# A change to a kernel

A Trainium2 kernel in raw Bass. Each change is traced through the code before it is run; then its result is given, and at the end why.

## The inputs

From the reference program:

~~~python
kernel_name = 'mk_macaron_d1_jaxref_r8_9120e1'
_drawn_inputs = setup_inputs
def setup_inputs(seed: int=0):
    np.random.seed(seed)
    _w = jnp.asarray
    def _L0_attn_setup():
        import jax, jax.numpy as jnp
        import numpy as np
        import math
        NUM_HEADS = 16
        ROPE_BASE = 10000.0
        def _rope_cos_sin(seq_len, head_dim, dtype):
            half = head_dim // 2
            inv_freq = 1.0 / ROPE_BASE ** (jnp.arange(0, head_dim, 2, dtype=jnp.float32) / head_dim)
            t = jnp.arange(seq_len, dtype=jnp.float32)
            freqs = jnp.einsum('i,j->ij', t, inv_freq)
            cos = jnp.cos(freqs).astype(dtype)[None, None]
            sin = jnp.sin(freqs).astype(dtype)[None, None]
            return (cos, sin)
        def _apply_rope(x, cos, sin):
            half = x.shape[-1] // 2
            x1, x2 = (x[..., :half], x[..., half:])
            return jnp.concatenate([x1 * cos - x2 * sin, x2 * cos + x1 * sin], axis=-1)
        key = jax.random.key(seed)
        ks = jax.random.split(key, 5)
        B, S, H = (2, 256, 256)
        scale = 1.0 / math.sqrt(H)
        return {'hidden_states': jax.random.normal(ks[0], (B, S, H), dtype=jnp.float32), 'Wq': jax.random.normal(ks[1], (H, H), dtype=jnp.float32) * scale, 'Wk': jax.random.normal(ks[2], (H, H), dtype=jnp.float32) * scale, 'Wv': jax.random.normal(ks[3], (H, H), dtype=jnp.float32) * scale, 'Wo': jax.random.normal(ks[4], (H, H), dtype=jnp.float32) * scale}
    _L0_attn_in = _L0_attn_setup()
    def _L0_ffn_setup():
        import jax, jax.numpy as jnp
        import numpy as np
        B, S, D = (2, 128, 256)
        E, F, TOP_K = (8, 176, 2)
        key = jax.random.key(seed)
        k1, k2, k3, k4, k5 = jax.random.split(key, 5)
        scale = 0.02
        return {'hidden_states': jax.random.normal(k1, (B, S, D), jnp.float32), 'gate_w': jax.random.normal(k2, (E, D), jnp.float32) * scale, 'w_gate': jax.random.normal(k3, (E, D, F), jnp.float32) * scale, 'w_up': jax.random.normal(k4, (E, D, F), jnp.float32) * scale, 'w_down': jax.random.normal(k5, (E, F, D), jnp.float32) * scale}
    _L0_ffn_in = _L0_ffn_setup()
    _d = {'L0_attn_hidden_states': _L0_attn_in['hidden_states'], 'L0_attn_Wq': _L0_attn_in['Wq'], 'L0_attn_Wk': _L0_attn_in['Wk'], 'L0_attn_Wv': _L0_attn_in['Wv'], 'L0_attn_Wo': _L0_attn_in['Wo'], 'L0_ffn_gate_w': _L0_ffn_in['gate_w'], 'L0_ffn_w_gate': _L0_ffn_in['w_gate'], 'L0_ffn_w_up': _L0_ffn_in['w_up'], 'L0_ffn_w_down': _L0_ffn_in['w_down']}
    _x0 = _d['L0_attn_hidden_states']
    _d['L0_attn_hidden_states'] = jax.random.normal(jax.random.fold_in(jax.random.key(seed), 1), (4, 1024, 256), dtype=_x0.dtype)
    del _x0
    return _d
def setup_inputs(seed=0):
    import zlib
    import numpy as np
    out = dict(_drawn_inputs(seed))
    spreads = {}
    factors = {'L0_ffn_gate_w': 6.682,
     'L0_ffn_w_gate': 5.861,
     'L0_ffn_w_up': 5.803,
     'L0_ffn_w_down': 5.792}
    for name, (base, spread) in spreads.items():
        noise = np.random.default_rng([zlib.crc32(name.encode()), seed]).standard_normal(out[name].shape)
        drawn = base * np.exp(spread * noise) if base else spread * noise
        out[name] = jnp.asarray(drawn.astype(out[name].dtype))
    for name, factor in factors.items():
        out[name] = (out[name] * factor).astype(out[name].dtype)
    return out
~~~

## The kernel

This version passes the check below. Parts that the changes do not touch are left out, as marked.

~~~python
from contextlib import ExitStack
import numpy as np
import concourse.bass as bass
from concourse import mybir
from concourse.alu_op_type import AluOpType as ALU
F32 = mybir.dt.float32
F32R = mybir.dt.float32r
BF16 = mybir.dt.bfloat16
I32 = mybir.dt.int32
U32 = mybir.dt.uint32
ACT = mybir.ActivationFunctionType
AX = mybir.AxisListType
P = 128
B, S, D = 4, 1024, 256
T = B * S
NT = T // P
TB = S // P
KD = D // P
E, F, TOPK = 8, 176, 2
FH = F // 2
SLOT_TILES = TOPK * NT + E - 1
EPS = 1e-5
NH, HD = 16, 16
HG = 4
NG = NH // HG
# ... lines 26 to 30 left out
CONST_AT = {}
# ... lines 32 to 34 left out
def constants():
    c = np.zeros((P, CONST_N), np.float32)
    def put(name, value):
        at, w = CONST_AT[name]
# ... lines 39 to 46 left out
    pos = (np.arange(NT)[None, :] % TB * P + p[:, None]).astype(np.float32)
# ... lines 48 to 50 left out
    put("sin", np.concatenate([-sin, sin], axis=2).reshape(P, -1))
    put("expert", np.repeat(np.arange(E), NT))
    put("full", np.tile(np.arange(NT) * P, E))
# ... lines 54 to 61 stand in the diff
    def inc(self, ins):
        ins.then_inc(self.sem, 1)
        self.n = self.n + 1
    def wait(self):
        self.eng.wait_ge(self.sem, self.n)
    def then_wait(self, ins):
        self.inc(ins)
        self.wait()
class Moments:
# ... lines 71 to 82 stand in the diff
        dve.tensor_scalar(self.variance[:, bass.ds(8 * i, 8)], self.mv[:, :, 1], EPS, None, ALU.add)
        dve.tensor_scalar(self.mean[:, bass.ds(8 * i, 8)], self.mv[:, :, 0], -1.0, None, ALU.mult)
def norm_factors(pool, own, minus_half, rstd, nmr, moments):
    own.then_wait(pool.memset(minus_half[:], -0.5))
    for i in range(NT // 8):
        eight = slice(8 * i, 8 * i + 8)
        own.then_wait(pool.tensor_tensor(rstd[:, eight], rstd[:, eight], minus_half[:], ALU.pow))
        pool.tensor_tensor(nmr[:, eight], nmr[:, eight], rstd[:, eight], ALU.mult).then_inc(moments, 1)
class Semaphores:
# ... lines 92 to 95 left out
    def new(self, name):
        self.taken.append(self.nc.alloc_semaphore(name=name))
        return self.taken[-1]
# ... lines 99 to 105 stand in the diff
            return ctx.enter_context(nc.sbuf_tensor(f"{tag}_{name}", shape, dt))
        def pb(name, shape, dt=F32):
            return ctx.enter_context(nc.psum_tensor(f"{tag}_{name}", shape, dt))
        def sem(name):
            return sems.new(f"{tag}_{name}")
# ... lines 111 to 123 left out
        stats = sb("stats", [P, 8, 6])
        mv = sb("mv", [P, 8, 2])
        minus_half = sb("minus_half", [P, 8])
# ... lines 127 to 129 left out
        after_lgT = carved[0]
        best = sb("best", [P, 4, 8])
        best_at = sb("best_at", [P, 4, 8], U32)
# ... lines 133 to 139 stand in the diff
        before_bf = sb("before_bf", [P, P], BF16)
        ones_bf = sb("ones_bf", [P, P], BF16)
        totals = sb("totals", [P, E, NT])
# ... lines 143 to 181 left out
        yb = carve(P, 8, TOPK, D)
# ... lines 183 to 197 left out
        stats_own, moments = sem("stats_own"), sem("moments")
# ... lines 199 to 214 left out
        y_in = [sem(f"y_in{i}") for i in range(8)]
        mixed, mix_own = sem("mixed"), sem("mix_own")
# ... lines 217 to 223 left out
        def is_tile(j):
            return not isinstance(j, int) or 0 <= j < SLOT_TILES
# ... lines 226 to 228 left out
        def _(sp):
            for e in range(E):
                if e >= 2:
                    sp.wait_ge(w_parts, 2 * (e - 1))
                sp.dma_start(gu_raw[:, e % 2, :, 0:F], gu_src(w_gate, e)).then_inc(gu_in[e % 2], 16)
                sp.dma_start(gu_raw[:, e % 2, :, F:2 * F], gu_src(w_up, e)).then_inc(gu_in[e % 2], 16)
# ... lines 235 to 248 stand in the diff
                                 x_sb[:, 8 * q:8 * q + 8, :]).then_inc(out_stored, 16)
                sp.wait_ge(out_stored, 64)
        @block.gpsimd
        def _(pool):
            own = Own(pool, w_own)
            norm_factors(pool, own, minus_half, rstd, nmr, moments)
            for e in range(E):
                pool.wait_ge(gu_in[e % 2], 32 * (e // 2 + 1))
                own.then_wait(pool.tensor_copy(gu_hi[:, e, :, :], gu_raw[:, e % 2, :, :]))
# ... lines 258 to 260 left out
                own.then_wait(pool.tensor_copy(dn_hi[:, e, :, :], dn_raw[:, e % 2, :, :]))
# ... lines 262 to 277 left out
            def step(j, u, token, pair):
                if token is not None:
                    wait(pool, xT_ready, j + 2)
                    gather((u + 5) % 4, token)
                if pair is not None:
                    scatter(j - 2, (u - 2) % 4, pair)
            def fixed_step(j):
                step(j, j % 4, token_i[:, j + 5:j + 6] if is_tile(j + 5) else None, pair_i[:, j - 2:j - 1] if is_tile(j - 2) else None)
# ... lines 286 to 288 left out
        def _(dve):
            dve.sem_inc(mixed, 8)
            own = Own(dve, dve_own)
# ... lines 292 to 302 stand in the diff
                dve.wait_ge(index_ready, t + 1)
                ins = dve.tensor_copy(choice[:, :, bass.ds(t, 1)].rearrange("p c a -> p (c a)"), best_at[:, u % 4, 0:TOPK])
                if last:
# ... lines 306 to 347 left out
            own.inc(dve.tensor_copy(before_bf[:], cst("before")))
# ... lines 349 to 367 left out
            begun = work[:, 0:E * NT].rearrange("p (e t) -> p e t", e=E)
# ... lines 369 to 391 left out
            own.then_wait(dve.tensor_scalar(flat, flat, -1.0, None, ALU.add))
            number = expert_f[:, :, 7]
            for k in range(6, -1, -1):
                own.then_wait(dve.scalar_tensor_tensor(packed_f[:, k % 2, :], number, 8.0, expert_f[:, :, k], ALU.mult, ALU.add))
# ... lines 396 to 398 left out
            tiles = cst("count")[:, 0:SLOT_TILES].unsqueeze(1).to_broadcast([P, 4, SLOT_TILES])
            for i in range(0, TOPK * NT // 16):
                for u in range(4):
                    four = bass.ds(16 * i + 4 * u, 4)
                    at = at_tile[:, u % 2, :, :]
                    dve.wait_ge(one_hot_used, 4 * i + u + 1)
                    dve.tensor_tensor(at, tiles, slot_j[:, four].unsqueeze(2).to_broadcast([P, 4, SLOT_TILES]), ALU.is_equal).then_inc(in_tile, 1)
                    dve.tensor_tensor(at_row[:, u % 2, :, :], rows, slot_p[:, four].unsqueeze(2).to_broadcast([P, 4, P]), ALU.is_equal)
                    dve.wait_ge(in_tile, 4 * i + u + 1)
                    dve.tensor_tensor(at, at, cst("pair1")[:, four].unsqueeze(2).to_broadcast([P, 4, SLOT_TILES]), ALU.mult).then_inc(one_hot_ready, 1)
# ... lines 409 to 411 left out
            own.then_wait(dve.tensor_copy(owner[:], ps_owner))
            own.then_wait(dve.tensor_scalar(empty[:], owner[:], 0.0, EMPTY, ALU.is_equal, ALU.mult))
            own.then_wait(dve.scalar_tensor_tensor(pair_i[:], owner[:], -1.0, empty[:], ALU.add, ALU.add))
            dve.tensor_scalar(token_i[:], pair_i[:], 1, None, ALU.logical_shift_right).then_inc(slots_ready, 1)
            def x_low(j, b):
                dve.wait_ge(xhi_ready, j + 1)
                wait(dve, gu_ready, j - 1)
                dve.tensor_tensor(xT_lo[:, b, :, :], ps_xT[b][:], xT_hi[:, b, :, :].bitcast(F32), ALU.subtract).then_inc(xlo_ready, 1)
            def h_product(j, b):
                dve.wait_ge(sg_ready, j + 1)
                wait(dve, hT_ready, j - 1)
                dve.tensor_tensor(h[:, b, :], ps_gu[b][:, F:2 * F], sg[:, b, :], ALU.mult).then_inc(h_ready, 1)
# ... lines 424 to 427 left out
            def steps(j, u):
# ... lines 429 to 431 left out
                if is_tile(j - 1):
                    h_low(j - 1, 1 - b)
                if is_tile(j + 2):
                    x_low(j + 2, b)
            x_low(0, 0)
            x_low(1, 1)
            expert_steps(dve, steps)
# ... lines 439 to 469 stand in the diff
                if u == 0:
                    act.wait_ge(moments, t // 8 + 1)
                wait(act, xn_stored[u], (t - u) * 2)
                wait(act, xn_turned, t - 7)
                act.activation(xn[:, u, :], x_sb[:, t, :], ACT.Identity, bias=nmr[:, bass.ds(t, 1)], scale=rstd[:, bass.ds(t, 1)]).then_inc(xn_ready, 1)
            def store(t, u):
                act.wait_ge(xn_ready, t + 1)
                act.dma_start(xn_dram[bass.ds(t * P, P), :], xn[:, u, :]).then_inc(xn_stored[u], 16)
            def turn_copy(i, u):
# ... lines 479 to 481 left out
                act.activation(xnT[:, u // 4, :, P * (u % 4):P * (u % 4) + P], ps_turn[u % 4], ACT.Copy).then_inc(xnT_even, 1)
# ... lines 483 to 500 left out
            def x_high(j, b):
                act.wait_ge(xT_ready, j + 1)
                wait(act, gu_ready, j - 1)
                act.activation(xT_hi[:, b, :, :], ps_xT[b][:], ACT.Copy).then_inc(xhi_ready, 1)
            def y_copy(j, u):
                act.wait_ge(y_ready, j + 1)
                wait(act, scattered[u], (j - u) * 4)
                act.activation(y_sb[:, u, :], ps_y[u % 2][:], ACT.Copy).then_inc(y_out, 1)
# ... lines 509 to 512 left out
            def h_high(j, b):
                act.wait_ge(hT_ready, j + 1)
                wait(act, y_ready, j - 1)
                act.activation(hT_hi[:, b, :, :], ps_hT[b], ACT.Copy).then_inc(hhi_ready, 1)
# ... lines 517 to 530 left out
        def _(pe):
# ... lines 532 to 538 left out
            def logits(q, b):
# ... lines 540 to 542 left out
                for k in range(KD):
                    mm = pe.matmul(ps_lgT[b], gate_sb[:, k, :], xnT[:, b, k, :], start=(k == 0), stop=(k == KD - 1))
                mm.then_inc(lgT_ready, 1)
# ... lines 546 to 552 stand in the diff
            def route(i, u):
                q, b = 2 * i + u // 4 - 1, 1 - u // 4
                turn(i, u)
                if u % 4 == 3 and not known(q, -1):
                    logits(q, b)
                if u % 4 == 1 and not known(q, -1, 0):
# ... lines 559 to 572 left out
            pe.sem_inc(one_hot_used, 2)
# ... lines 574 to 584 left out
            def turn_x(j, u):
                b = u % 2
                pe.wait_ge(gathered[u], (j - u) * 4 + 16)
                wait(pe, xlo_ready, j - 1)
                for k in range(KD):
                    mm = pe.transpose(ps_xT[b][:, k, :], xg[:, u, k * P:(k + 1) * P], ident)
                mm.then_inc(xT_ready, 1)
# ... lines 592 to 633 left out
            def eight(i, n=8):
                e = experts(i) + [None, None]
                for u in range(n):
                    steps(8 * i + u, u % 4, (e[u + 2], e[u]))
            for i in range(SLOT_TILES // 8):
                eight(i)
            eight(SLOT_TILES // 8, SLOT_TILES % 8 + 2)
def known(n, *values):
    return isinstance(n, int) and n in values
# ... lines 643 to 648 stand in the diff
          for half in range(2) for j in range(4 * half + 4) for pair in range(2)]
N1, N2, NV = len(UNITS1), len(UNITS2), len(UNITS2) // 2
CUTS = [n for n, (half, j, _, _, _) in enumerate(UNITS2) if j >= 4 * half]
# ... lines 652 to 654 left out
MAX_ROW = len(TERMS) * HD
ROWS = MAX_ROW + 2
RING = 4
def first_pass_schedule():
    times = [nq + (V_SHARE * UNITS2[s - LAG][3] if s % 2 and s >= LAG else 0) for s, (_, _, _, nq, _) in enumerate(UNITS2)]
    done, total, all_keys = sum(times[:MAX_STEP]), sum(times), sum(n for _, _, _, n in UNITS1)
    at = all_keys * (1 - done / total)
# ... lines 662 to 692 left out
class Stacks:
    def __init__(self, ctx, nc, sems, qk_dram):
        def sb(name, shape):
            return ctx.enter_context(nc.sbuf_tensor(f"st_{name}", shape, BF16))
        self.qk_dram = qk_dram
        self.q = [sb(f"q{i}", [ROWS, HG, S]) for i in range(RING)]
        self.k = [sb(f"k{i}", [ROWS, HG, S]) for i in range(RING)]
        self.zeros, self.ones = sb("zeros", [HG * TB, P]), sb("ones", [HG * TB, P])
# ... lines 701 to 706 stand in the diff
    def row(self, stack, part):
        return stack[MAX_ROW + part:MAX_ROW + part + 1, :, :].rearrange("o h (i s) -> o (h i) s", s=P)
# ... lines 709 to 725 stand in the diff
            return ctx.enter_context(nc.sbuf_tensor(f"p_{name}", shape, dt))
        def pb(name, shape, dt=F32):
            return ctx.enter_context(nc.psum_tensor(f"p_{name}", shape, dt))
# ... lines 729 to 744 stand in the diff
        ps_v = [pb(f"ps_v{i}", [P, D]) for i in range(2)]
        ps_rT = [pb(f"ps_rT{i}", [P, 2 * KD, P]) for i in range(2)]
        pool_own, moments = sem("pool_own"), sem("moments")
        xn_ready, xT_ready, xhi_ready, xlo_ready = sem("xn_ready"), sem("xT_ready"), sem("xhi_ready"), sem("xlo_ready")
# ... lines 749 to 791 stand in the diff
            def add(t, b):
                pool.wait_ge(angled, t + 1)
                wait(pool, rT_ready, t - 1)
                pool.tensor_tensor(roped[:, b, :].rearrange("p (a j h) -> p a h j", j=HD, h=HG),
# ... lines 796 to 805 stand in the diff
            def x_low(t, b):
                dve.wait_ge(xhi_ready, t + 1)
                wait(dve, qkv_ready, t - 1)
                dve.tensor_tensor(xT_lo[:, b, :, :], ps_xT[b][:], xT_hi[:, b, :, :].bitcast(F32), ALU.subtract).then_inc(xlo_ready, 1)
            def turn_angles(t, b):
# ... lines 811 to 814 left out
                sin = cst("sin").rearrange("p (t d) -> p t d", d=HD)[:, bass.ds(t, 1), :].to_broadcast(halves)
                x = ps_qk[b][:].rearrange("p (h d) -> p h d", d=HD)
                dve.tensor_tensor(by_cos[:, b, :].rearrange("p (h d) -> p h d", d=HD), x, cos, ALU.mult)
                y = by_sin[:, b, :].rearrange("p (h d) -> p h d", d=HD)
                dve.tensor_tensor(y[:, :, 0:HD // 2], x[:, :, HD // 2:HD], sin[:, :, 0:HD // 2], ALU.mult)
                dve.tensor_tensor(y[:, :, HD // 2:HD], x[:, :, 0:HD // 2], sin[:, :, HD // 2:HD], ALU.mult).then_inc(angled, 1)
            def rest(t, u):
# ... lines 822 to 840 stand in the diff
                act.wait_ge(xT_ready, t + 1)
                wait(act, qkv_ready, t - 1)
                act.activation(xT_hi[:, b, :, :], ps_xT[b][:], ACT.Copy).then_inc(xhi_ready, 1)
            def v_copy(t, b):
                act.wait_ge(qkv_ready, t + 1)
                act.activation(v_sb[:, bass.ds(t // TB, 1), :, bass.ds(t % TB, 1), :].rearrange("p b g t d -> p (b t) g d"),
# ... lines 847 to 854 stand in the diff
                act.activation(beside(rT_mid, u), rT_rest[:, u % 2, :, :], ACT.Copy).then_inc(rmid_ready, 1)
            def step(t, u):
                b = u % 2
                if is_tile(t + 2):
                    normalise(t + 2, b)
                if is_tile(t + 1):
                    x_high(t + 1, 1 - b)
# ... lines 862 to 875 stand in the diff
            ident = cst("ident")
            def turn_x(t, b):
                pe.wait_ge(xn_ready, t + 1)
                wait(pe, xlo_ready, t - 1)
                for k in range(KD):
                    mm = pe.transpose(ps_xT[b][:, k, :], xn[:, b, k * P:(k + 1) * P], ident)
                mm.then_inc(xT_ready, 1)
# ... lines 883 to 899 left out
            def step(t, u):
                b = u % 2
                if is_tile(t + 1):
                    turn_x(t + 1, 1 - b)
                if is_tile(t):
# ... lines 905 to 911 stand in the diff
    with Semaphores(nc) as sems, ctx:
        def sb(name, shape, dt=F32):
            return ctx.enter_context(nc.sbuf_tensor(f"a_{name}", shape, dt))
        def pb(name, shape, dt=F32):
            return ctx.enter_context(nc.psum_tensor(f"a_{name}", shape, dt))
        def sem(name):
            return sems.new(f"a_{name}")
# ... lines 919 to 931 left out
        max_in = [sem(f"max_in{i}") for i in range(RING)]
# ... lines 933 to 971 left out
        def _(sp):
            def send_max(g, b):
                sp.wait_ge(max_row_ready, g + 1)
                for part in range(2):
                    sp.dma_start(stacks.row(q_st[b], part), max_row[:, part, :]).then_inc(max_in[b], 16)
            send_max(0, 0)
            def group(g, b):
                if not (isinstance(g, int) and g > NGR - RING):
                    wait(sp, scored, N2 * g)
# ... lines 981 to 985 left out
        def _(pool):
            def copy_v(g, b):
                wait(pool, pv_done, NV * (g - 1))
                pool.tensor_copy(v_st[b % 2][:, :, :, 0:HD],
                                 v_sb[:].rearrange("p b g t d -> p (b g) t d")[:, bass.ds(g, 1), :, :]
                                 .rearrange("p o t (h d) -> p (o t) h d", d=HD)).then_inc(v_copied, 1)
            copy_v(0, 0)
            zero = pool.to_reg(0.0)
            def group(g, b):
# ... lines 995 to 1001 stand in the diff
                        copy_v(g + 1, (b + 1) % 2)
            groups(pool, group)
        @block.vector
        def _(dve):
            def read_unit(b, r, n, bank):
                h, i, k0, nk = UNITS1[r]
# ... lines 1008 to 1014 stand in the diff
                    dve.tensor_tensor_reduce(unused[:, bank, 0:nk], ps, cst("mask")[:, HALF - nk:HALF], 1.0, NEG, ALU.add, ALU.max, at).then_inc(taken, 1)
                else:
                    dve.tensor_reduce(at, ps, AX.X, ALU.max).then_inc(taken, 1)
                if r == N1 - 1:
                    dve.wait_ge(taken, n + 1)
                    late = max_a[:, b % 2, :, TB // 2:TB]
                    dve.tensor_tensor(late, late, max_b[:, b % 2, :, :], ALU.max).then_inc(max_ready, 1)
            def rows_of_max(g, n, bank):
                dve.wait_ge(passed, n + 1)
                turned = ps_m[bank][0:HG * TB, 0:P]
                dve.tensor_scalar(max_row[:, 0, :], turned, -1.0, None, ALU.mult).then_inc(max_high, 1)
                dve.wait_ge(max_high, g + 1)
                dve.scalar_tensor_tensor(max_row[:, 1, :], turned, -1.0, max_row[:, 0, :], ALU.mult, ALU.subtract).then_inc(taken, 1)
                dve.wait_ge(taken, n + 1)
                dve.sem_inc(max_row_ready, 1)
            def divide(g, half, n, bank):
# ... lines 1031 to 1033 left out
                dve.reciprocal(recip[:, half, :, :], sums[:, :, :, HD]).then_inc(recip_ready, 1)
                dve.wait_ge(recip_ready, 2 * g + half + 1)
                to = v_sb[:].rearrange("p b g t d -> p (b g) t d")[:, bass.ds(g, 1), 4 * half:4 * half + 4, :]
                to = to.rearrange("p o t (h d) -> p (o t) h d", d=HD)
                dve.tensor_tensor(to, sums[:, :, :, 0:HD], recip[:, half, :, :].unsqueeze(3).to_broadcast([P, 4, HG, HD]), ALU.mult).then_inc(taken, 1)
            for b in range(2):
                dve.memset(v_st[b][:, :, :, HD:HD + 1], 1.0)
                dve.memset(v_st[b][:, :, :, HD + 1:2 * HD], 0.0).then_inc(padded, 1)
# ... lines 1042 to 1076 left out
        def _(pe):
# ... lines 1078 to 1090 left out
            def second_unit(g, b, s):
                half, j, q0, nq, pair = UNITS2[s]
# ... lines 1093 to 1128 left out
            def group(g, b):
                def pass_on(step):
                    for kind, ahead, r, n, bank in step:
                        to = (b + ahead) % RING
# ... lines 1133 to 1159 left out
def output_phase(nc, cst, x_sb, variance, mean, v_sb, wo_hi, wo_lo, out):
    ctx = ExitStack()
    with Semaphores(nc) as sems, ctx:
        def sb(name, shape, dt=F32):
            return ctx.enter_context(nc.sbuf_tensor(f"o_{name}", shape, dt))
        def pb(name, shape, dt=F32):
            return ctx.enter_context(nc.psum_tensor(f"o_{name}", shape, dt))
        def sem(name):
            return sems.new(f"o_{name}")
# ... lines 1169 to 1171 left out
        stats = sb("stats", [P, 8, 6])
        mv = sb("mv", [P, 8, 2])
        stats_own = sem("stats_own")
# ... lines 1175 to 1180 left out
        def tiles(eng, step):
            for t in range(8):
                step(t, t % 4)
            for i in range(2, NT // 4 - 1):
                for u in range(4):
                    step(4 * i + u, u)
            for t in range(NT - 4, NT + 1):
                step(t, t % 4)
        def is_tile(t):
            return not isinstance(t, int) or 0 <= t < NT
# ... lines 1191 to 1197 left out
        def _(pe):
# ... lines 1199 to 1214 left out
            def step(t, u):
                if is_tile(t + 2):
                    turn(t + 2, (u + 2) % 4)
                if is_tile(t - 1):
                    product(t - 1, (u - 1) % 4)
# ... lines 1220 to 1223 left out
        def _(act):
# ... lines 1225 to 1233 left out
            def step(t, u):
                if is_tile(t + 3):
                    fetch(t + 3, (u + 3) % 4)
                if is_tile(t):
                    high(t, u)
# ... lines 1239 to 1242 left out
        def _(dve):
# ... lines 1244 to 1247 left out
            def add(t, b):
                dve.wait_ge(o_ready, t + 1)
                dve.tensor_tensor(x_sb[:, t, :], ps_o[b][:], x_sb[:, t, :], ALU.add).then_inc(summed, 1)
            moments_of = Moments(dve, stats_own, stats, mv, x_sb, variance, mean)
            def step(i, u):
                t = 8 * i + u
                if is_tile(t):
                    low(t, u % 4)
                if is_tile(t - 2):
                    add(t - 2, u % 2)
                if is_tile(t - 3):
                    dve.wait_ge(summed, t - 2)
                    moments_of.tile(t - 3, (u - 3) % 8)
                    if u == 2:
                        moments_of.eight(i - 1)
# ... lines 1263 to 1269 left out
def setup_phase(nc, consts, x, gate_w, wq, wk, wv, wo, const_sb, x_sb, gate_sb, qkv_hi, qkv_lo, wo_hi, wo_lo, variance, mean):
    ctx = ExitStack()
    with ctx:
# ... lines 1273 to 1278 left out
        stats = ctx.enter_context(nc.sbuf_tensor("s_stats", [P, 8, 6], F32))
        mv = ctx.enter_context(nc.sbuf_tensor("s_mv", [P, 8, 2], F32))
        x_in = [ctx.enter_context(nc.semaphore(f"s_x_in{q}")) for q in range(4)]
        stats_own = ctx.enter_context(nc.semaphore("s_stats_own"))
# ... lines 1283 to 1286 left out
        def cst(name):
            at, w = CONST_AT[name]
# ... lines 1289 to 1303 left out
        def _(act):
            for q in range(1, 4):
                load_x(act, q)
            for m in range(4):
                act.wait_ge(turned, m + 2)
                act.activation(parts(m)[0].rearrange("p k (c o) -> p k c o", c=2), ps[m][:], ACT.Copy).then_inc(hi_done, 1)
# ... lines 1310 to 1323 left out
        def _(dve):
            moments_of = Moments(dve, stats_own, stats, mv, x_sb, variance, mean)
            for q in range(4):
                dve.wait_ge(x_in[q], 16)
                for u in range(8):
                    moments_of.tile(8 * q + u, u)
# ... lines 1330 to 1337 left out
def program(nc, consts, x, gate_w, w_gate, w_up, w_down, wq, wk, wv, wo, out, phases=("ffn1", "attn", "ffn2")):
    ctx = ExitStack()
    with ctx:
        def sb(name, shape, dt=F32):
            return ctx.enter_context(nc.sbuf_tensor(name, shape, dt))
# ... lines 1343 to 1345 left out
        gate_sb = sb("gate_sb", [P, KD, E])
        qkv_hi, qkv_lo = (sb(f"qkv_{p}", [P, KD, 3 * D], F32R) for p in ("hi", "lo"))
        wo_hi, wo_lo = (sb(f"wo_{p}", [P, KD, D], F32R) for p in ("hi", "lo"))
        xn_dram = nc.dram_tensor("xn_dram", [T, D], F32, kind="Internal").ap()
        y_dram = nc.dram_tensor("y_dram", [T * TOPK, D], F32, kind="Internal").ap()
        qk_dram = nc.dram_tensor("qk_dram", [3, B, 2 * KD, P, S], BF16, kind="Internal").ap()
        def cst(name):
            at, w = CONST_AT[name]
            return const_sb[:, at:at + w]
        v_sb = sb("v_sb", [P, B, NG, TB, HG * HD])
# ... lines 1356 to 1373 stand in the diff
    import concourse.bacc as bacc
    from concourse.bass_utils import run_bass_kernel_spmd
    nc = bacc.Bacc("TRN2", target_bir_lowering=False, num_devices=1)
# ... lines 1377 to 1382 left out
~~~

## The check

Each version is built for the chip and then run in the instruction-level simulator with its race detector on. The run must end, and the outputs must be finite and agree with the reference within bounds. A version can fail by a data race, a semaphore race, a deadlock, NaN or inf, wrong values, a read of memory that it has not written, or a refusal by the build. The simulator fills memory that was never written with NaN and refuses most reads of bytes that still belong to an earlier tile. The race detector takes semaphore waits and drains, with what follows from them, as order. Queue order serves between TensorE's matmuls and transposes, except in the row-tile case below; on another engine it does not order a compute instruction's write after an earlier compute instruction's read, whatever the distance. It also counts as data races, when nothing orders them, two engines on one PSUM bank and 32-partition quadrant, reads included; two matmuls from different row tiles of one tiling mode into one bank and quadrant; and two Pool instructions in which different Q7 cores both read or both write the same 16 partitions, the cores being counted from each operand's start partition. A wait on an engine's compute instruction covers its earlier compute instructions. Most reads of SBUF or PSUM bytes last written under another tensor's name are refused, padding included.

## Change 1, to the kernel above

~~~diff
--- before.py
+++ after.py
@@ -54,8 +54,6 @@
     put("count", np.arange(128))
     put("pair1", TOPK * (P * np.arange(NT)[None, None, :] + p[:, None, None]) + np.arange(TOPK)[None, :, None] + 1)
     return c
-def alone(eng):
-    eng.nop(nofuse=True)
 class Own:
     def __init__(self, eng, sem):
         self.eng, self.sem, self.n = eng, sem, 0
@@ -71,12 +69,19 @@
     def __init__(self, dve, sem, stats, mv, x_sb, variance, mean):
         self.dve, self.sem, self.stats, self.mv, self.x_sb, self.variance, self.mean = dve, sem, stats, mv, x_sb, variance, mean
     def tile(self, t, u):
-        alone(self.dve)
         self.dve.bn_stats(self.stats[:, u, :], self.x_sb[:, t, :]).then_inc(self.sem, 1)
+    def four(self, i, var_ready):
+        dve = self.dve
+        dve.wait_ge(self.sem, 8 * i + 4)
+        at = 4 * (i % 2)
+        for u in range(4):
+            dve.bn_aggr(self.mv[:, at + u, :], self.stats[:, at + u, :]).then_inc(self.sem, 1)
+        dve.wait_ge(self.sem, 8 * i + 8)
+        dve.tensor_scalar(self.variance[:, 4 * i:4 * i + 4], self.mv[:, at:at + 4, 1], EPS, None, ALU.add)
+        dve.tensor_scalar(self.mean[:, 4 * i:4 * i + 4], self.mv[:, at:at + 4, 0], -1.0, None, ALU.mult).then_inc(var_ready, 1)
     def eight(self, i):
         dve = self.dve
         dve.wait_ge(self.sem, 16 * i + 8)
-        alone(dve)
         for u in range(8):
             dve.bn_aggr(self.mv[:, u, :], self.stats[:, u, :]).then_inc(self.sem, 1)
         dve.wait_ge(self.sem, 16 * i + 16)
@@ -99,7 +104,7 @@
     def __exit__(self, *_):
         self.nc.clear_and_free_semaphores(self.taken)
         self.nc.all_engine_barrier()
-def ffn_phase(nc, tag, cst, x_sb, rstd, nmr, gate_sb, w_gate, w_up, w_down, xn_dram, y_dram, spare, out):
+def ffn_phase(nc, tag, cst, x_sb, rstd, nmr, w_mix, gate_sb, w_gate, w_up, w_down, xn_dram, y_dram, spare, out):
     ctx = ExitStack()
     with Semaphores(nc) as sems, ctx:
         def sb(name, shape, dt=F32):
@@ -133,7 +138,6 @@
         gap = sb("gap", [P, NT])
         egap = sb("egap", [P, NT])
         den = sb("den", [P, NT])
-        w_mix = sb("w_mix", [P, TOPK, NT])
         choice = sb("choice", [P, TOPK, NT])
         hot = sb("hot", [P, TOPK, E, NT])
         hot_sum = sb("hot_sum", [P, E * NT], BF16)
@@ -235,14 +239,12 @@
                 sp.dma_start(dn_raw[:, e % 2, :, :], w_down[e, :, :].rearrange("(c p) d -> p c d", p=FH)).then_inc(dn_in[e % 2], 16)
             for q in range(4):
                 sp.wait_ge(scattered[q], 16 * len(range(q, SLOT_TILES, 4)))
-            for i in range(0, NT // 8):
-                for u in range(8):
-                    t = 8 * i + u
+            if out is not None:
+                for t in range(NT):
                     sp.wait_ge(mixed, t - 7 + 8)
-                    sp.dma_start(yb[:, u, :, :].rearrange("p c d -> p (c d)"),
-                                 y_dram[bass.ds(t * P * TOPK, P * TOPK), :].rearrange("(p c) d -> p (c d)", c=TOPK)
-                                 ).then_inc(y_in[u], 16)
-            if out is not None:
+                    sp.dma_start(yb[:, t % 8, :, :].rearrange("p c d -> p (c d)"),
+                                 y_dram[t * P * TOPK:(t + 1) * P * TOPK, :].rearrange("(p c) d -> p (c d)", c=TOPK)
+                                 ).then_inc(y_in[t % 8], 16)
                 for q in range(4):
                     sp.wait_ge(mixed, 8 + 8 * (q + 1))
                     sp.dma_start(out[q * 8 * P:(q + 1) * 8 * P, :].rearrange("(t p) d -> p t d", p=P),
@@ -292,11 +294,9 @@
             def take_max(i, u):
                 if u % 4 == 0:
                     dve.wait_ge(logits_done, 2 * i + u // 4 + 1)
-                    alone(dve)
                 dve.max(best[:, u % 4, :], ps_lg[u // 4][:, u % 4, :]).then_inc(best_ready, 1)
             def take_index(t, u):
                 dve.wait_ge(best_ready, t + 1)
-                alone(dve)
                 dve.max_index(best_at[:, u % 4, :], best[:, u % 4, :], ps_lg[u // 4][:, u % 4, :]).then_inc(index_ready, 1)
                 dve.tensor_tensor(gap[:, bass.ds(t, 1)], best[:, u % 4, 1:2], best[:, u % 4, 0:1], ALU.subtract)
             def keep_index(t, u, last=False):
@@ -439,31 +439,17 @@
             def mix(t, u, c):
                 dve.scalar_tensor_tensor(x_sb[:, t, :], yb[:, u, c, :], w_mix[:, c, bass.ds(t, 1)], x_sb[:, t, :],
                                          ALU.mult, ALU.add).then_inc(mixed if c else mix_own, 1)
-            def mix_step(i, u):
-                t = 8 * i + u
+            def mix_step(t, u):
                 dve.wait_ge(y_in[u], 2 * (t - u) + 16)
                 mix(t, u, 0)
-                if not known(t, 0):
+                if t > 0:
                     dve.wait_ge(mix_own, t)
                     mix(t - 1, (u - 1) % 8, 1)
-                if out is None and not known(t, 0, 1):
-                    dve.wait_ge(mixed, 8 + t - 1)
-                    moments_of.tile(t - 2, (u - 2) % 8)
-                    if u == 1:
-                        moments_of.eight(i - 1)
-            moments_of = Moments(dve, stats_own, stats, mv, x_sb, rstd, nmr)
-            for u in range(8):
-                mix_step(0, u)
-            for i in range(1, NT // 8):
-                for u in range(8):
-                    mix_step(i, u)
-            dve.wait_ge(mix_own, NT)
-            mix(NT - 1, 7, 1)
-            if out is None:
-                for t in (NT - 2, NT - 1):
-                    dve.wait_ge(mixed, 8 + t + 1)
-                    moments_of.tile(t, t % 8)
-                moments_of.eight(NT // 8 - 1)
+            if out is not None:
+                for t in range(NT):
+                    mix_step(t, t % 8)
+                dve.wait_ge(mix_own, NT)
+                mix(NT - 1, 7, 1)
         @block.scalar
         def _(act):
             def normalise(t, u):
@@ -546,7 +532,6 @@
             def turn_logits(q, b):
                 pe.wait_ge(lgT_out, q + 1)
                 wait(pe, index_ready, 4 * (q - 1))
-                alone(pe)
                 for u in range(4):
                     mm = pe.transpose(ps_lg[b][:, u, :], lgT[:, b, P * u:P * u + P], ident[0:E, 0:E])
                 mm.then_inc(logits_done, 1)
@@ -643,6 +628,9 @@
 def wait(eng, semaphore, value):
     if not isinstance(value, int) or value > 0:
         eng.wait_ge(semaphore, value)
+YB = 4
+RTS = 3
+AHEAD = 8
 UNITS1 = [(h, i, k0, n) for h in range(HG) for i in range(TB)
           for k0, n in ([(0, P * (i + 1))] if i < TB // 2 else [(0, HALF), (HALF, P * (i + 1) - HALF)])]
 UNITS2 = [(half, j, max(HALF * half, P * j), HALF * (half + 1) - max(HALF * half, P * j), pair)
@@ -701,6 +689,7 @@
         self.filled = sems.new("st_filled")
         self.loaded = [sems.new(f"st_loaded{i}") for i in range(RING)]
         self.ones_in = [sems.new(f"st_ones_in{i}") for i in range(RING)]
+        self.stored = [sems.new(f"st_stored{u}") for u in range(RTS)]
     def fill(self, pool):
         pool.memset(self.zeros[:], 0.0).then_inc(self.filled, 1)
         pool.memset(self.ones[:], 1.0).then_inc(self.filled, 1)
@@ -709,17 +698,24 @@
     def load_ones(self, sp, b):
         for part in range(2):
             sp.dma_start(self.row(self.k[b], part), self.ones[:]).then_inc(self.ones_in[b], 16)
-    def load(self, sp, g, b):
+    def wait_stored(self, sp, batch):
+        for u in range(RTS):
+            sp.wait_ge(self.stored[u], 48 * len(range(u, TB // 2 * (batch + 1), RTS)))
+    def load(self, sp, g, b, which=range(8)):
+        issue = 0
         for qk, stack in ((0, self.q[b]), (1, self.k[b])):
             parts = self.qk_dram.rearrange("z b c (f r) s -> z (b c f) r s", f=2)[:, bass.ds((g // NG) * 2 * NG + g % NG + qk * NG, 1), :, :]
             parts = parts.rearrange("z o (j h) s -> (z o) j (h s)", j=HD)
             for first, n in RUNS:
                 part = TERMS[first][qk]
                 src = parts[part:part + 1].to_broadcast([n, HD, HG * S]) if qk == 0 else parts[part:part + n]
-                sp.dma_start(stack[HD * first:HD * (first + n), :, :].rearrange("p h s -> p (h s)"), src).then_inc(self.loaded[b], 16)
+                issue += 1
+                if issue - 1 in which:
+                    sp.dma_start(stack[HD * first:HD * (first + n), :, :].rearrange("p h s -> p (h s)"), src).then_inc(self.loaded[b], 16)
         for part in range(2):
-            sp.dma_start(self.row(self.q[b], part), self.zeros[:]).then_inc(self.loaded[b], 16)
-def projection_phase(nc, cst, x_sb, rstd, nmr, v_sb, qkv_hi, qkv_lo, qk_dram, stacks):
+            if issue + part in which:
+                sp.dma_start(self.row(self.q[b], part), self.zeros[:]).then_inc(self.loaded[b], 16)
+def projection_phase(nc, cst, x_sb, rstd, nmr, w_mix, y_dram, v_sb, qkv_hi, qkv_lo, qk_dram, stacks):
     ctx = ExitStack()
     with Semaphores(nc) as sems, ctx:
         def sb(name, shape, dt=F32):
@@ -729,16 +725,18 @@
         def sem(name):
             return sems.new(f"p_{name}")
         QK = 2 * D
-        minus_half = sb("minus_half", [P, 8])
+        minus_half = sb("minus_half", [P, 4])
+        yb = sb("yb", [P, YB, TOPK, D])
+        stats, mv = sb("stats", [P, 8, 6]), sb("mv", [P, 8, 2])
         xn = sb("xn", [P, 2, D])
         xT_hi = sb("xT_hi", [P, 2, KD, P], F32R)
         xT_lo = sb("xT_lo", [P, 2, KD, P], F32R)
         by_cos = sb("by_cos", [P, 2, QK])
         by_sin = sb("by_sin", [P, 2, QK])
         roped = sb("roped", [P, 2, QK])
-        rT_hi = sb("rT_hi", [P, 4, 2 * KD, 2 * P], BF16)
-        rT_mid = sb("rT_mid", [P, 4, 2 * KD, 2 * P], BF16)
-        rT_lo = sb("rT_lo", [P, 4, 2 * KD, 2 * P], BF16)
+        rT_hi = sb("rT_hi", [P, RTS, 2 * KD, 2 * P], BF16)
+        rT_mid = sb("rT_mid", [P, RTS, 2 * KD, 2 * P], BF16)
+        rT_lo = sb("rT_lo", [P, RTS, 2 * KD, 2 * P], BF16)
         rT_rest = sb("rT_rest", [P, 2, 2 * KD, P])
         ps_xT = [pb(f"ps_xT{i}", [P, KD, P]) for i in range(2)]
         ps_qk = [pb(f"ps_qk{i}", [P, QK]) for i in range(2)]
@@ -749,43 +747,62 @@
         qkv_ready, v_out, angled, roped_ready = sem("qkv_ready"), sem("v_out"), sem("angled"), sem("roped_ready")
         rT_ready, rhi_ready, rest_ready, rmid_ready, rlo_ready = (
             sem("rT_ready"), sem("rhi_ready"), sem("rest_ready"), sem("rmid_ready"), sem("rlo_ready"))
-        stored = [sem(f"stored{i}") for i in range(4)]
+        stored = stacks.stored
+        y_in = [sem(f"y_in{i}") for i in range(YB)]
+        begun, mixed, stats_own, var_ready = sem("begun"), sem("mixed"), sem("stats_own"), sem("var_ready")
         block = ctx.enter_context(nc.Block())
         def tiles(eng, step):
-            for t in range(8):
-                step(t, t)
-            for i in range(1, NT // 8 - 1):
-                for u in range(8):
-                    step(8 * i + u, u)
-            for t in range(NT - 8, NT + 3):
+            for t in range(-AHEAD - 1, NT + 3):
                 step(t, t % 8)
         def is_tile(t):
             return not isinstance(t, int) or 0 <= t < NT
         def beside(rT, u):
-            return rT[:, u // 2, :, P * (u % 2):P * (u % 2) + P]
+            return rT[:, u // 2 % RTS, :, P * (u % 2):P * (u % 2) + P]
         @block.sync
         def _(sp):
-            for b in range(B):
-                for u in range(TB // 2):
-                    sp.wait_ge(rlo_ready, TB * b + 2 * u + 2)
-                    for part, rT in enumerate((rT_hi, rT_mid, rT_lo)):
-                        to = qk_dram[part, b, :, :, 2 * P * u:2 * P * (u + 1)]
-                        sp.dma_start(to.rearrange("c r s -> r c s"), rT[:, u, :, :]).then_inc(stored[u], 16)
-                if b < RING - 1:
-                    for u in range(TB // 2):
-                        sp.wait_ge(stored[u], 48 * (b + 1) + 16)
-                    if b == 0:
-                        sp.wait_ge(stacks.filled, 2)
-                        for i in range(RING):
-                            stacks.load_ones(sp, i)
-                    stacks.load(sp, b, b)
-            for u in range(TB // 2):
-                sp.wait_ge(stored[u], 48 * B + 16)
+            def load_y(t):
+                wait(sp, mixed, t - YB + 1)
+                sp.dma_start(yb[:, t % YB, :, :].rearrange("p c d -> p (c d)"),
+                             y_dram[t * P * TOPK:(t + 1) * P * TOPK, :].rearrange("(p c) d -> p (c d)", c=TOPK)).then_inc(y_in[t % YB], 16)
+            def store(pair):
+                b, u = pair // (TB // 2), pair % (TB // 2)
+                sp.wait_ge(rlo_ready, 2 * pair + 2)
+                for part, rT in enumerate((rT_hi, rT_mid, rT_lo)):
+                    to = qk_dram[part, b, :, :, 2 * P * u:2 * P * (u + 1)]
+                    sp.dma_start(to.rearrange("c r s -> r c s"), rT[:, pair % RTS, :, :]).then_inc(stored[pair % RTS], 16)
+            def load_stack(g, quarter):
+                if quarter == 0:
+                    stacks.wait_stored(sp, g // NG)
+                stacks.load(sp, g, g, range(2 * quarter, 2 * quarter + 2))
+            def step(t, u):
+                if is_tile(t + AHEAD + 3):
+                    load_y(t + AHEAD + 3)
+                if t >= 5 and t % 2 == 1:
+                    store((t - 5) // 2)
+                if t >= 12 and t % 2 == 0 and (t - 12) // 8 < RING - 1:
+                    load_stack((t - 12) // 8, (t - 12) % 8 // 2)
+            for t in range(2):
+                load_y(t)
+            sp.wait_ge(stacks.filled, 2)
+            for i in range(RING):
+                stacks.load_ones(sp, i)
+            tiles(sp, step)
+            store(NT // 2 - 1)
+            stacks.wait_stored(sp, B - 1)
         @block.gpsimd
         def _(pool):
             own = Own(pool, pool_own)
             stacks.fill(pool)
-            norm_factors(pool, own, minus_half, rstd, nmr, moments)
+            own.then_wait(pool.memset(minus_half[:], -0.5))
+            def mix_first(t):
+                pool.wait_ge(y_in[t % YB], 16 * (t // YB + 1))
+                pool.scalar_tensor_tensor(x_sb[:, t, :], yb[:, t % YB, 0, :], w_mix[:, 0, t:t + 1], x_sb[:, t, :],
+                                          ALU.mult, ALU.add).then_inc(begun, 1)
+            def norm_factors_of(i):
+                four = slice(4 * i, 4 * i + 4)
+                pool.wait_ge(var_ready, i + 1)
+                own.then_wait(pool.tensor_tensor(rstd[:, four], rstd[:, four], minus_half[:], ALU.pow))
+                pool.tensor_tensor(nmr[:, four], nmr[:, four], rstd[:, four], ALU.mult).then_inc(moments, 1)
             def r_low(t, u):
                 pool.wait_ge(rmid_ready, t + 1)
                 pool.tensor_tensor(beside(rT_lo, u), rT_rest[:, u % 2, :, :], beside(rT_mid, u), ALU.subtract).then_inc(rlo_ready, 1)
@@ -796,10 +813,14 @@
                                    by_cos[:, b, :].rearrange("p (a h j) -> p a h j", j=HD, h=HG),
                                    by_sin[:, b, :].rearrange("p (a h j) -> p a h j", j=HD, h=HG), ALU.add).then_inc(roped_ready, 1)
             def step(t, u):
+                if t % 4 == 1 and is_tile(t + 3):
+                    norm_factors_of((t + 3) // 4)
+                if is_tile(t + AHEAD + 1):
+                    mix_first(t + AHEAD + 1)
                 if is_tile(t):
                     add(t, u % 2)
                 if is_tile(t - 3):
-                    r_low(t - 3, (u - 3) % 8)
+                    r_low(t - 3, t - 3)
             tiles(pool, step)
         @block.vector
         def _(dve):
@@ -822,19 +843,32 @@
                 dve.wait_ge(rhi_ready, t + 1)
                 wait(dve, rlo_ready, t - 1)
                 dve.tensor_tensor(rT_rest[:, u % 2, :, :], ps_rT[u % 2][:], beside(rT_hi, u), ALU.subtract).then_inc(rest_ready, 1)
+            moments_of = Moments(dve, stats_own, stats, mv, x_sb, rstd, nmr)
+            def mix_second(t):
+                dve.wait_ge(begun, t + 1)
+                dve.scalar_tensor_tensor(x_sb[:, t, :], yb[:, t % YB, 1, :], w_mix[:, 1, t:t + 1], x_sb[:, t, :],
+                                         ALU.mult, ALU.add).then_inc(mixed, 1)
             def step(t, u):
-                if is_tile(t + 1):
+                if t >= 0 and is_tile(t + 1):
                     x_low(t + 1, (u + 1) % 2)
                 if is_tile(t):
                     turn_angles(t, u % 2)
+                if is_tile(t + AHEAD):
+                    mix_second(t + AHEAD)
                 if is_tile(t - 2):
-                    rest(t - 2, (u - 2) % 8)
-            x_low(0, 0)
+                    rest(t - 2, t - 2)
+                if is_tile(t + AHEAD - 1):
+                    dve.wait_ge(mixed, t + AHEAD)
+                    moments_of.tile(t + AHEAD - 1, (t + AHEAD - 1) % 8)
+                    if (t + AHEAD) % 4 == 0:
+                        moments_of.four((t + AHEAD) // 4 - 1, var_ready)
+                if t == -1:
+                    x_low(0, 0)
             tiles(dve, step)
         @block.scalar
         def _(act):
             def normalise(t, b):
-                act.wait_ge(moments, t // 8 + 1)
+                act.wait_ge(moments, t // 4 + 1)
                 wait(act, xT_ready, t - 1)
                 act.activation(xn[:, b, :], x_sb[:, t, :], ACT.Identity, bias=nmr[:, bass.ds(t, 1)], scale=rstd[:, bass.ds(t, 1)]).then_inc(xn_ready, 1)
             def x_high(t, b):
@@ -847,8 +881,8 @@
                                ps_v[b][:].rearrange("p (a g d) -> p a g d", a=1, g=NG), ACT.Copy).then_inc(v_out, 1)
             def r_high(t, u):
                 act.wait_ge(rT_ready, t + 1)
-                if u % 2 == 0:
-                    act.wait_ge(stored[u // 2], 6 * (t - u) + 16)
+                if t % 2 == 0 and t // 2 >= RTS:
+                    act.wait_ge(stored[t // 2 % RTS], 48 * (t // 2 // RTS))
                 act.activation(beside(rT_hi, u), ps_rT[u % 2][:], ACT.Copy).then_inc(rhi_ready, 1)
             def r_mid(t, u):
                 act.wait_ge(rest_ready, t + 1)
@@ -862,14 +896,9 @@
                 if is_tile(t):
                     v_copy(t, b)
                 if is_tile(t - 2):
-                    r_high(t - 2, (u - 2) % 8)
+                    r_high(t - 2, t - 2)
                 if is_tile(t - 3):
-                    r_mid(t - 3, (u - 3) % 8)
-            for u in range(4):
-                act.sem_inc(stored[u], 16)
-            normalise(0, 0)
-            normalise(1, 1)
-            x_high(0, 0)
+                    r_mid(t - 3, t - 3)
             tiles(act, step)
         @block.tensor
         def _(pe):
@@ -905,7 +934,6 @@
                     project(t, b)
                 if is_tile(t - 2):
                     turn_r(t - 2, b)
-            turn_x(0, 0)
             tiles(pe, step)
 def attention_phase(nc, cst, v_sb, stacks):
     ctx = ExitStack()
@@ -995,7 +1023,6 @@
                 for c, n in enumerate(CUTS):
                     pool.wait_ge(exp_done, N2 * g + n + 1)
                     tri = probs[:, n % 4, :, 0:P]
-                    alone(pool)
                     pool.affine_select(out=tri, in_=tri, compare_op=ALU.is_ge, fill=zero, base=0, pattern=[[0, 2], [1, P]],
                                        channel_multiplier=-1).then_inc(cut_done, 1)
                     if c == 8 and not is_last(g):
@@ -1008,7 +1035,6 @@
                 dve.wait_ge(passed, n + 1)
                 if not known(n, 0, 1, 2):
                     dve.wait_ge(taken, n - 2)
-                alone(dve)
                 ps = ps_m[bank][:, 0:nk]
                 at = max_a[:, b % 2, h, i:i + 1] if k0 == 0 else max_b[:, b % 2, h, i - 4:i - 3]
                 if k0 + nk == P * (i + 1):
@@ -1356,18 +1382,19 @@
         spare = v_sb[:].rearrange("p b g t d -> p (b g t d)")
         x_sb = sb("x_sb", [P, NT, D])
         rstd, nmr = sb("rstd", [P, NT]), sb("nmr", [P, NT])
+        w_mix = sb("w_mix", [P, TOPK, NT])
         setup_phase(nc, consts, x, gate_w, wq, wk, wv, wo, const_sb, x_sb, gate_sb, qkv_hi, qkv_lo, wo_hi, wo_lo, rstd, nmr)
         last = phases[-1]
         if "ffn1" in phases:
-            ffn_phase(nc, "f1", cst, x_sb, rstd, nmr, gate_sb, w_gate, w_up, w_down, xn_dram, y_dram, spare, out if last == "ffn1" else None)
+            ffn_phase(nc, "f1", cst, x_sb, rstd, nmr, w_mix, gate_sb, w_gate, w_up, w_down, xn_dram, y_dram, spare, out if last == "ffn1" else None)
         if "attn" in phases:
             with Semaphores(nc) as sems, ExitStack() as stacks_ctx:
                 stacks = Stacks(stacks_ctx, nc, sems, qk_dram)
-                projection_phase(nc, cst, x_sb, rstd, nmr, v_sb, qkv_hi, qkv_lo, qk_dram, stacks)
+                projection_phase(nc, cst, x_sb, rstd, nmr, w_mix, y_dram, v_sb, qkv_hi, qkv_lo, qk_dram, stacks)
                 attention_phase(nc, cst, v_sb, stacks)
             output_phase(nc, cst, x_sb, rstd, nmr, v_sb, wo_hi, wo_lo, out if last == "attn" else None)
         if "ffn2" in phases:
-            ffn_phase(nc, "f2", cst, x_sb, rstd, nmr, gate_sb, w_gate, w_up, w_down, xn_dram, y_dram, spare, out)
+            ffn_phase(nc, "f2", cst, x_sb, rstd, nmr, w_mix, gate_sb, w_gate, w_up, w_down, xn_dram, y_dram, spare, out)
 INPUTS = ["L0_attn_hidden_states", "L0_ffn_gate_w", "L0_ffn_w_gate", "L0_ffn_w_up", "L0_ffn_w_down",
           "L0_attn_Wq", "L0_attn_Wk", "L0_attn_Wv", "L0_attn_Wo"]
 def kernel(**inputs):
~~~

### Trace

1. Hunks in order.
   - `alone` and its uses go.
   - `Moments.four` arrives: four tiles at a time, mv and stats half `i % 2`.
   - `w_mix` moves from `ffn_phase` to `program`.
   - ffn SP and DVE mix only when `out is not None`.
   - New constants YB=4, RTS=3, AHEAD=8.
   - `Stacks` gains `stored[3]`, `wait_stored`, and `load` by parts.
   - Projection gains `yb`, `stats`, `mv`, `y_in`, `begun`, `mixed`, `var_ready`; rT has 3 slots; `tiles` runs t=-9..34.
   - SP becomes a stepped program. Pool does mix_first and the factors. DVE does mix_second and moments. ACT and PE lose their prologues.

2. `alone`. It was a nop without a wait or an increment. At `take_index` the line `dve.wait_ge(best_ready, t + 1)` remains, `logits_done`, `index_ready`, `passed`, `taken` and `exp_done` remain at other uses, and `Moments.eight` keeps its wait on `self.sem`. No order went with the nops, since they carried neither a wait nor an increment.

3. Who writes what mix reads? f1's SP still waits `scattered[q]` for every slot tile before its phase ends, and `Semaphores.__exit__` ends with `all_engine_barrier`. So `y_dram` is complete. `w_mix` is one tensor of one name, written in f1 and rewritten in f2 across barriers.

4. yb ring. `load_y(0)` and `load_y(1)` precede the loop; step -9 loads 2, step -8 loads 3. `load_y(4)` waits mixed>=1, and step 20 loads 31 after mixed>=28. Does this cover Pool's read of the slot? mix_first increments `begun`, mix_second waits `begun >= t+1` and then increments `mixed`, so both reads precede the load. y_in[t%4] reaches 16*(t//4+1), with one DMA in flight per semaphore.

5. Operand legality of `pool.scalar_tensor_tensor`: all operands are SBUF F32 from partition 0, with a [P,1] pointer scalar. No PSUM is involved, and the cores keep their own partitions. The Trainium skill, "GPSIMD Engine Reference", bars PSUM and does not list this opcode for Pool. Build acceptance stays a residual risk.

6. Moments. DVE step t does mix_second(t+8), then waits mixed>=t+8 and runs bn_stats on tile t+7 in slot (t+7)%8. At t=-4 tiles 0..3 are ready: four(0) waits 4, adds 4, waits 8. At t=0: four(1) waits 12, adds 4, waits 16. At t=24: four(7) waits 60, then 64. The counts match 4 stats plus 4 aggr per group. Can four(2)'s bn_aggr overwrite mv columns 0..3 while four(0)'s tensor_scalar still reads them? The waits in four(1) are met only by DVE instructions issued after that tensor_scalar, and a wait covers earlier ones. Stats slots are likewise freed by the 8i+8 wait.

7. Factors. The last tensor_scalar increments `var_ready` and covers the rstd write too. Pool at t=-3 runs i=0 after var_ready>=1; at t=25 it runs i=7 after var_ready>=8. The pow is awaited through own before nmr reads it. ACT normalise(0) at t=-2 waits moments>=1, normalise(4) at t=2 waits 2, and normalise(28) at t=26 waits 8. Distinct columns are touched otherwise.

8. Removed prologues. ACT: normalise(0) at -2 with u=6, b=0; normalise(1) at -1, b=1; x_high(0, 0) at -1. PE: turn_x(0, 0) at -1 with b=1. DVE: x_low(0,0) at -1, while `t >= 0` keeps the usual call from repeating it. Tiles 0 and 1 are each done once.

9. rT slots. `beside` now takes the absolute tile: slot t//2%3, half t%2. Pair 3 (tile 6) reuses slot 0; ACT waits stored[0]>=48, three DMAs of pair 0. Pair 15 waits stored[0]>=240, which is pairs 0,3,6,9,12. No later pair of that slot can be in flight, because its store waits `rlo_ready` behind this r_high. DVE's read of hi and Pool's read of mid precede `rlo_ready`, hence the store. Parity for ps_rT and rT_rest remains tile%2.

10. SP stores and stacks. Store pair 0 at t=5, pair 3 at 11, pair 14 at 33, pair 15 after the loop. load_stack(0,0) at t=12 waits stored 96, 48, 48 for pairs 0..3, exactly those issued. g=1 at 20 and g=2 at 28 are batch 0, since g//NG=0. Quarters end at t=34 with g=2, quarter 3. Is eight the issue count? RUNS is left out; the new default `range(8)` fits three runs for q and k plus two zero rows. The printed lines do not settle it further. zeros and ones are covered by `filled >= 2`. Final wait_stored(3) asks 288, 240, 240: 6, 5 and 5 pairs.

11. Cycle? Take step 24. Pool at 25 waits var_ready 8 from DVE step 24. DVE there needs x_high(25) and r_high(22) from ACT step 24, and rlo_ready>=21 from Pool step 23. ACT needs normalise(26), moments>=7, from Pool step 21, and stored pair 8 from SP step 21. SP's last load_y at step 20 needs mixed 28 from DVE step 19. At the start: SP preloads, Pool -9 mixes tile 0, DVE -8 finishes it, and SP at -7 needs mixed>=1 for tile 4. Every dependence points to an earlier step or to an earlier part of the same one.

12. Space in projection per partition: x_sb 32768, qkv 12288, wo 4096, v_sb 32768, stacks 65536+512, xn 2048, xT 4096, rope buffers 12288, rT 18432, rest 4096, yb 8192. That is 197120 bytes, plus small tensors of roughly 850: 197970. The limit is about 212992, leaving 15022 for constants. Their widths are left out; the named ones suggest about 10.5 KiB. rT gives back 6144 against yb's 8192, so growth is about 2.5 KiB. Tight, without a shown overflow.

13. f2 mix: `mixed` still starts at 8, SP waits t+1, y_in[u] waits 2*(t-u)+16, and mix(t-1) waits mix_own>=t. The last tile's second half follows mix_own 32. Arithmetic order per element is unchanged in both phases.

14. Forecast: no fault follows from the printed lines. The riskiest new access is SP's reload of a yb slot read by two engines, closed by `wait(sp, mixed, t - YB + 1)` behind `begun`. Remaining doubts are the Pool opcode at the build and the unseen constant widths.

Verdict before the run: it passes the check (chance of passing: 76 in 100).

### Result

The version was refused by the build.

~~~text
ValueError: I-7662: Engine Pool is invalid for TensorScalarPtr instruction. Must be DVE. A scalar_tensor_tensor runs only on the Vector engine (DVE), and the compiler refuses the program. Use nc.vector.scalar_tensor_tensor
  line 824, in _: tiles(pool, step)
  line 756, in tiles: step(t, t % 8)
  line 819, in step: mix_first(t + AHEAD + 1)
  line 799, in mix_first: pool.scalar_tensor_tensor(x_sb[:, t, :], yb[:, t % YB, 0, :], w_mix[:, 0, t:t + 1], x_sb[:, t, :],
~~~

## Trying a fix

The build accepts `scalar_tensor_tensor` only on DVE, lowering it as TensorScalarPtr. Lines 824, 756 and 819 lead through `tiles` and `step` to line 799, where the change's `mix_first` issues it as `pool.scalar_tensor_tensor`; the refusal falls at Pool's first step, t=-9, tile 0. Trace step 5 checked memories and partitions and left this opcode as a risk only. A repair must give the first half of the mix to an engine that may run it, keep y_in before it, and keep the halves ordered, as `begun` does. Two Pool `tensor_tensor` instructions would also do, with a wait between them; DVE keeps the single instruction, one tile ahead of `mix_second`, as the old mix did. No other printed Pool line issues this opcode.

~~~diff
--- before.py
+++ after.py
@@ -795,8 +795,4 @@
             stacks.fill(pool)
             own.then_wait(pool.memset(minus_half[:], -0.5))
-            def mix_first(t):
-                pool.wait_ge(y_in[t % YB], 16 * (t // YB + 1))
-                pool.scalar_tensor_tensor(x_sb[:, t, :], yb[:, t % YB, 0, :], w_mix[:, 0, t:t + 1], x_sb[:, t, :],
-                                          ALU.mult, ALU.add).then_inc(begun, 1)
             def norm_factors_of(i):
                 four = slice(4 * i, 4 * i + 4)
@@ -816,6 +812,4 @@
                 if t % 4 == 1 and is_tile(t + 3):
                     norm_factors_of((t + 3) // 4)
-                if is_tile(t + AHEAD + 1):
-                    mix_first(t + AHEAD + 1)
                 if is_tile(t):
                     add(t, u % 2)
@@ -845,4 +839,8 @@
                 dve.tensor_tensor(rT_rest[:, u % 2, :, :], ps_rT[u % 2][:], beside(rT_hi, u), ALU.subtract).then_inc(rest_ready, 1)
             moments_of = Moments(dve, stats_own, stats, mv, x_sb, rstd, nmr)
+            def mix_first(t):
+                dve.wait_ge(y_in[t % YB], 16 * (t // YB + 1))
+                dve.scalar_tensor_tensor(x_sb[:, t, :], yb[:, t % YB, 0, :], w_mix[:, 0, t:t + 1], x_sb[:, t, :],
+                                         ALU.mult, ALU.add).then_inc(begun, 1)
             def mix_second(t):
                 dve.wait_ge(begun, t + 1)
@@ -854,4 +852,6 @@
                 if is_tile(t):
                     turn_angles(t, u % 2)
+                if is_tile(t + AHEAD + 1):
+                    mix_first(t + AHEAD + 1)
                 if is_tile(t + AHEAD):
                     mix_second(t + AHEAD)
~~~

DVE already runs this opcode. Step t mixes the first half of tile t+9, loaded by SP at step t-2 after mixed>=t+6 from DVE step t-3, so no cycle appears. `begun` still reaches 32 and orders the halves; `mixed` still frees yb behind both reads. No bytes or semaphores are added. A second fault may yet appear, because the build stopped before the remaining engines of the projection and the later phases; the removed nops and left-out counts weigh most. Chance of passing: 77 in 100.

The patched version passed the check.

The run confirms that DVE may issue both halves and that waits, counts and space hold in the check; the patched version was not run on a chip. The patch cures the fault. It gives up the sharing of the mix between Pool and DVE: Pool keeps the factors, which it already computed before the change, and takes no part in the mix. The step rule given with the patch has exceptions at the start: tiles 0 and 1 are loaded before the loop, and `load_y` waits on `mixed` only from tile 4 on. The alternative of two Pool `tensor_tensor` instructions was not run.

## Why change 1 failed

The deciding rule comes from the build's message: an instruction belongs to the engines that accept its opcode, and this one belongs to DVE alone. Memory, shapes and waits play no part in the refusal.

Before the change, both halves of the mix stood in `ffn_phase` as `dve.scalar_tensor_tensor`, so the rule was kept there.

On a chip. The build refuses this version, so no program exists and nothing reaches a chip.

On a chip. The build refuses this version, so no program exists and nothing reaches a chip.

The trace in hindsight. Step 5 went wrong. It checked memory, partitions and dtype, but not the engine's right to the instruction, which it left as "a residual risk". The printed code gave a hint: every printed `scalar_tensor_tensor` of the earlier kernel is on `dve`, while Pool's printed arithmetic is `tensor_tensor`, `tensor_copy`, `memset` and `affine_select`. In the printed code the call was the first of its kind on that engine, and step 14 still ranked the yb reload above it; the verdict that followed was wrong.

Step 12's listed sizes do add to 197120 bytes, but "Tight" rested on a guessed constant width. The growth of about 2.5 KiB is not yb against rT alone, which gives 2048 bytes: it also takes the projection's new stats and mv, 256 bytes, and w_mix, 256 bytes, which now stays allocated through the projection. The patched version adds no tensor and passes, so the space suffices.

The refusal settles none of the waits traced in the later steps for the failing version. The pass supports what they say of the parts that the patch leaves alone.

To carry over. When a change issues an instruction on an engine where the printed kernel never used it, here `scalar_tensor_tensor` on Pool, settle whether that engine accepts the opcode before tracing its semaphores and slots.
